# Where the bucket scatter sends empty pair slots: a clamp to spare DRAM rows in place of the indirect DMA's bounds check

A Trainium2 kernel in Tile, reviewed for correctness before it was run.

## The reference

~~~python
import numpy as np
import jax
import jax.numpy as jnp
def _softmax(x, axis=-1):
    return jax.nn.softmax(x, axis=axis)
def _gelu(x):
    return jax.nn.gelu(x, approximate=True)
def _silu(x):
    return jax.nn.silu(x)
def _sigmoid(x):
    return jax.nn.sigmoid(x)
def _layernorm(x, axis=-1, eps=1e-05):
    m = jnp.mean(x, axis=axis, keepdims=True)
    v = jnp.var(x, axis=axis, keepdims=True)
    return (x - m) / jnp.sqrt(v + eps)
def _scatter_add(tgt, idx, src, axis=0):
    return tgt.at[idx].add(src)
def _segment_sum(src, seg, n):
    return jax.ops.segment_sum(src, seg, n)
kernel_name = 'mk_gnn_resnorm_d1_gnn_r8_99b27d'
def setup_inputs(seed: int=0):
    np.random.seed(seed)
    _w = jnp.asarray
    def _rec_inputs():
        import jax
        import jax.numpy as jnp
        _gk = jax.random.key(seed)
        x = -0.0003713 + 1 * jax.random.normal(jax.random.fold_in(_gk, 1), (6250, 128), jnp.float32)
        _s = jax.random.randint(jax.random.fold_in(_gk, 2), (100000,), 0, 6250, jnp.int32)
        _d = jax.random.randint(jax.random.fold_in(_gk, 3), (100000,), 0, 6250, jnp.int32)
        _loop = jnp.arange(6250, dtype=jnp.int32)
        src = jnp.concatenate([_s, _d, _loop])
        dst = jnp.concatenate([_d, _s, _loop])
        _o = jnp.argsort(dst, stable=True)
        src = src[_o]
        dst = dst[_o]
        edge_attr_128 = 5.93493e-05 + 1.00006 * jax.random.normal(jax.random.fold_in(_gk, 11), (206250, 128), jnp.float32)
        return (x, src, dst, edge_attr_128)
    x, src, dst, edge_attr_128 = _rec_inputs()
    def _L0_gnn_setup():
        import jax, jax.numpy as jnp
        import numpy as np
        N_NODES = 12500
        N_EDGES = 75000
        HIDDEN = 128
        key = jax.random.key(seed)
        ks = jax.random.split(key, 12)
        s = 0.05
        x = jax.random.normal(ks[0], (N_NODES, HIDDEN), dtype=jnp.float32)
        edge_index = jax.random.randint(ks[1], (2, N_EDGES), 0, N_NODES, dtype=jnp.int64)
        edge_features = jax.random.normal(ks[2], (N_EDGES, HIDDEN), dtype=jnp.float32)
        global_feat = jax.random.normal(ks[3], (1, HIDDEN), dtype=jnp.float32)
        W_c = jax.random.normal(ks[4], (3 * HIDDEN, HIDDEN), dtype=jnp.float32) * s
        b_c = jnp.zeros((HIDDEN,), dtype=jnp.float32)
        W1 = jax.random.normal(ks[5], (HIDDEN, HIDDEN), dtype=jnp.float32) * s
        b1 = jnp.zeros((HIDDEN,), dtype=jnp.float32)
        W2 = jax.random.normal(ks[6], (HIDDEN, HIDDEN), dtype=jnp.float32) * s
        b2 = jnp.zeros((HIDDEN,), dtype=jnp.float32)
        W3 = jax.random.normal(ks[7], (HIDDEN, HIDDEN), dtype=jnp.float32) * s
        b3 = jnp.zeros((HIDDEN,), dtype=jnp.float32)
        return {'x': x, 'edge_index': edge_index, 'edge_features': edge_features, 'global_feat': global_feat, 'W_c': W_c, 'b_c': b_c, 'W1': W1, 'b1': b1, 'W2': W2, 'b2': b2, 'W3': W3, 'b3': b3}
    _L0_gnn_all = _L0_gnn_setup()
    _L0_gnn_in = {k: v for k, v in _L0_gnn_all.items() if k in ('global_feat', 'W_c', 'b_c', 'W1', 'b1', 'W2', 'b2', 'W3', 'b3')}
    del _L0_gnn_all
    return {'x': x, 'src': src, 'dst': dst, 'edge_attr_128': edge_attr_128, 'L0_gnn_global_feat': _L0_gnn_in['global_feat'], 'L0_gnn_W_c': _L0_gnn_in['W_c'], 'L0_gnn_b_c': _L0_gnn_in['b_c'], 'L0_gnn_W1': _L0_gnn_in['W1'], 'L0_gnn_b1': _L0_gnn_in['b1'], 'L0_gnn_W2': _L0_gnn_in['W2'], 'L0_gnn_b2': _L0_gnn_in['b2'], 'L0_gnn_W3': _L0_gnn_in['W3'], 'L0_gnn_b3': _L0_gnn_in['b3']}
def reference(x, src, dst, edge_attr_128, L0_gnn_global_feat, L0_gnn_W_c, L0_gnn_b_c, L0_gnn_W1, L0_gnn_b1, L0_gnn_W2, L0_gnn_b2, L0_gnn_W3, L0_gnn_b3):
    import jax
    import jax.numpy as jnp
    def _L0_gnn_ref(x, edge_index, edge_features, global_feat, W_c, b_c, W1, b1, W2, b2, W3, b3):
        import jax, jax.numpy as jnp
        import numpy as np
        N_NODES = 12500
        N_EDGES = 75000
        HIDDEN = 128
        n = x.shape[0]
        row = edge_index[0]
        edge_aggr = jnp.zeros((n, HIDDEN), dtype=x.dtype).at[row].add(edge_features)
        reps = n // global_feat.shape[0]
        global_expand = jnp.repeat(global_feat, reps, axis=0)
        combined = jnp.concatenate([x, edge_aggr, global_expand], axis=-1) @ W_c + b_c
        h = jax.nn.softplus(combined @ W1 + b1)
        h = jax.nn.softplus(h @ W2 + b2)
        return h @ W3 + b3
    edge_index = jnp.stack([src, dst])
    x = _layernorm(x + _L0_gnn_ref(x, edge_index, edge_attr_128, L0_gnn_global_feat, L0_gnn_W_c, L0_gnn_b_c, L0_gnn_W1, L0_gnn_b1, L0_gnn_W2, L0_gnn_b2, L0_gnn_W3, L0_gnn_b3), axis=-1)
    return x
_drawn_inputs = setup_inputs
def setup_inputs(seed=0):
    import zlib
    import numpy as np
    out = dict(_drawn_inputs(seed))
    spreads = {'L0_gnn_b_c': (0.0, 0.8),
     'L0_gnn_b1': (0.0, 0.8),
     'L0_gnn_b2': (0.0, 0.303),
     'L0_gnn_b3': (0.0, 0.1)}
    factors = {}
    for name, (base, spread) in spreads.items():
        noise = np.random.default_rng([zlib.crc32(name.encode()), seed]).standard_normal(out[name].shape)
        drawn = base * np.exp(spread * noise) if base else spread * noise
        out[name] = jnp.asarray(drawn.astype(out[name].dtype))
    for name, factor in factors.items():
        out[name] = (out[name] * factor).astype(out[name].dtype)
    return out
~~~

## The kernel before

This version passed the check below.

Parts that the change does not touch are left out, as marked.

~~~python
from contextlib import ExitStack
import concourse.bass as bass
import concourse.tile as tile
from concourse import mybir
from concourse._compat import with_exitstack
F32 = mybir.dt.float32
BF16 = mybir.dt.bfloat16
F16 = mybir.dt.float16
I32 = mybir.dt.int32
I16 = mybir.dt.int16
U8 = mybir.dt.uint8
AF = mybir.ActivationFunctionType
ALU = mybir.AluOpType
DVE = mybir.EngineType.DVE
PSUM = bass.MemoryType.PSUM
P = 128
BL = 196
EPS = 1e-5
GROUPS = (28, 72, 124, 124, 124, 128, 124, 122)
ROOM, MIXED, CUT = 46, 7, 4
MIXED_ROOM = 2 * MIXED + 1
ROOMS = (46, 40, 46)
ROWS_PER = (3.3126, 2.8437, 3.3282)
MIXED_PER = 0.5
ROWS_SD, MIXED_SD = 2.016, 0.5
LEAST, LEAST_MIXED = 3.9, 3.6
ABOVE, ABOVE_MIXED, ABOVE_LEFT = 500.0, 100.0, 1200.0
GAP = 5
TARGETS = (1, 3, 5, 8, 10, 13, 15, 18, 20, 23, 25, 28, 30, 33, 36, 38)
LOAD_COLS = 16
RUN = 4
PN = 122
STEP = 16
QUAD = 4
BLOCK = 2 * QUAD
SB = 32
PAIRS = 3
THREE = 3
MARK = 1024
NOWHERE = 1 << 20
FAR = float(1 << 15)
LOAD_CHUNKS = 8
AHEAD = 6
FILL, DUE = 3, 8
ROW = 136
SETS = 6
FILL_BUCKETS = 4
FILLS, SLACK = 30.0, 60.0
HALF = 4
SCATTER = 1.3
LOADED, CODED, COMPARED, GATHERED, SETTLED = 36.0, 21.0, 17.5, 14.0, 10.5
FIRST = 24.0
SOON, FLAGGED = 4.0, 15.9
SHARE = 2
PREP, LAG = 0.85, 11.0
TOGETHER, BEHIND = 2, 1
AT_END, FIRST_STEPS = 4, 9
MATCHED, MULTIPLIED, RATE = 9.0, 1.5, 0.58
NODES = (3, 4)
TURNED = 2048
APART = 3
BATCH = 4
SPAN = 48
SUMS = 2
ROWS = 4
BANKS = 3
TABLES = 6
LANES = 12
SYNC = mybir.DependencyInfo(mybir.DependencyClass.Sync, mybir.DependencyReason.DATA)
NO_SYNC = mybir.DependencyInfo(mybir.DependencyClass.NoSync, mybir.DependencyReason.SCHED_ONLY)
PLAIN = (("iota", BL + 1), ("part", 1), ("ident", P), ("weight", 1), ("most", 1), ("dump", 1),
         ("by_slot", P), ("bucket_of", 7), ("quad_of", QUAD), ("twice", P // 2), ("half_p", 1),
         ("before", P), ("awaited", 2 * (2 * max(GROUPS) // QUAD)))
HALVES = tuple((name, P) for name in ("ident", "wide", "rank", "lower", "same", "earlier", "through",
                                      "lower_or_all"))
WEIGHTS = (("wc0", P), ("wc1", P), ("wc2", P), ("w1", P), ("w2", P), ("w3", P), ("b3", P), ("cols", 4))
def node_tiles(n):
    late = (-(-n // BL) - 2) * BL
    assert 0 < n - late <= 4 * P
    return [(a, min(4 * P, late - a)) for a in range(0, late, 4 * P)] + [(late, n - late)]
def node_blocks(n):
    return [(a, min(P, n0 + w - a)) for n0, w in node_tiles(n) for a in range(n0, n0 + w, P)]
def tables_of(n_buckets):
    import numpy as np
    k, f = np.arange(P)[:, None], np.arange(P)[None, :]
    quad, bucket = k // SB, k % SB
    q_same, b_same = f // SB == quad, f % SB == bucket
    first, last = bucket == 0, bucket == n_buckets - 1
    t = {}
    t["iota"] = np.arange(BL + 1)[None, :]
    t["part"] = k
    t["ident"] = k == f
    t["weight"] = 2.0 ** (k - 64.0)
    t["most"] = 2.5 * t["weight"]
    t["dump"] = (k == PN - 1) * n_buckets
    t["by_slot"] = MARK + 2 * (f % 64) + f // 64
    rows_per = np.where(first, ROWS_PER[0], np.where(last, ROWS_PER[2], ROWS_PER[1])) * QUAD
    mixed_per = ~first * (QUAD * MIXED_PER)
    room = np.where(first, ROOMS[0], np.where(last, ROOMS[2], ROOMS[1])) * P + 0.5
    t["bucket_of"] = np.concatenate([~first, 2 * last - 1, first * FAR, first, rows_per, mixed_per,
                                     room], axis=1)
    t["quad_of"] = (np.arange(QUAD)[None, :] == quad) * 0.5
    t["twice"] = 2 * np.arange(P // 2)[None, :]
    t["half_p"] = k % 64
    t["before"] = -1.0 * ((f % SB - bucket == 1) & q_same)
    quads = np.arange(2 * max(GROUPS) // QUAD)[None, :] + 1
    t["awaited"] = np.concatenate([quads * rows_per, quads * mixed_per], axis=1)
    t["wide"] = 256.0 * (k == f)
    t["rank"] = MARK * (k == f) + (f > k)
    t["lower"] = q_same & (f > k)
    t["same"] = b_same
    t["earlier"] = b_same & (f > k)
    t["through"] = q_same & (f >= k)
    t["lower_or_all"] = t["lower"].astype(int) + (q_same & (f % SB == 0))
    return [np.concatenate([np.broadcast_to(np.asarray(t[n], np.float32), (P, w)) for n, w in names],
                           axis=1) for names in (PLAIN, HALVES)]
@with_exitstack
# ... lines 118 to 131 left out
):
    nc = tc.nc
    N, D = n_nodes, x.shape[2]
    blocks = node_blocks(N)
    assert D == P
    NB = -(-N // BL)
    TB = sum(GROUPS)
    NC = 2 * TB
    assert NB <= SB and NB % 2 == 0
    KB = QUAD * SB
    NF = real_edges - (PN - 1) * NC
# ... lines 143 to 146 left out
    W = D + 1
# ... lines 148 to 152 left out
    G = len(groups)
    B_MAX = max(GROUPS)
    Q_MAX = 2 * B_MAX // QUAD
    assert Q_MAX <= 128
    STRIDE = ROOM + MIXED_ROOM
    ROWS_ALL = NB * STRIDE * P
# ... lines 159 to 169 left out
    def certain(k, col, room, per):
        if col >= NC:
            return room * P
        rows = (per * col - below(group_of(col))[k] if col <= gap_at
                else room * P - per * (NC - col) - left(group_of(col))[k])
        return max(0.0, rows - 2)
    def sure(b, col):
        return int(certain(0, col, rooms[b], ROWS_PER[kind[b]]) // P)
    def sure_mixed(col):
        pairs = int(2 * certain(1, col, MIXED_ROOM / 2, MIXED_PER) // P)
        return min(CUT, pairs // 2) if pairs < 2 * CUT + 1 else (pairs - 1) // 2
    def sure_shared(col):
        return 2 * certain(1, col, MIXED_ROOM / 2, MIXED_PER) >= (2 * CUT + 1) * P
    def mixed_at(j):
        return 2 * j + (j >= CUT)
    def untouched(k, room, per):
        return max(0, int((per * (NC - gap_at) - left(GAP)[k] - 2) // P))
    def first_chunk(b, mixed=False):
        return b * STRIDE - (MIXED_ROOM if mixed else 0)
    const = ctx.enter_context(tc.tile_pool(name="const", bufs=1))
    dram = ctx.enter_context(tc.tile_pool(name="dram", bufs=1, space=bass.MemoryType.DRAM))
    plain = const.tile(list(plain_in.shape), F32, name="plain")
    half = const.tile(list(half_in.shape), BF16, name="half")
    def named(t, widths):
# ... lines 194 to 198 left out
        return found
    of_plain, of_half = named(plain, PLAIN), named(half, HALVES)
    iota_f, part_f, ident = (of_plain[n] for n in ("iota", "part", "ident"))
    weight, most = (of_plain[n] for n in ("weight", "most"))
    ident_h, wide_h = (of_half[n] for n in ("ident", "wide"))
    ones = const.tile([P, P], F32, name="ones")
    ones_h = const.tile([P, P], BF16, name="ones_h")
    zero_c = const.tile([P, ROW - W], F32, name="zero_c")
    sums_t = const.tile([P, NB * BL], F32, name="sums_t")
    most_of = const.tile([KB, 6 * G], F32, name="most_of")
    many_i = const.tile([1, 1], I32, name="many_i")
    c_bias = const.tile([P, 1], F32, name="c_bias")
    weights_sb = const.tile(list(weights_in.shape), F32, name="weights_sb")
    of_weights = named(weights_sb, WEIGHTS)
    w_sb = {n: of_weights[n] for n in ("w1", "w2", "w3")}
    cols = of_weights["cols"]
    x_t = const.tile([P, N], F32, name="x_t")
    fold = const.tile([P, 2, D], F32, name="fold")
    z_bias = const.tile([P, 1], F32, name="z_bias")
    neg_z = const.tile([P, 1], F32, name="neg_z")
    b2_c = const.tile([P, 1], F32, name="b2_c")
    neg_b2 = const.tile([P, 1], F32, name="neg_b2")
    b3_all = const.tile([P, D], F32, name="b3_all")
    rows_by = dram.tile([ROWS_ALL, ROW], F32, name="rows_by")
    totals = dram.tile([N + 2, D], F32, name="totals")
    put = {"todo": []}
    def rows_dma(out, in_):
        for _ in range(2):
            if put["todo"]:
                put["todo"].pop(0)()
        sync_dma(out, in_)
    def sync_dma(out, in_):
        return nc.sync.dma_start(out, in_).ins
    def blocks_of(w):
        return [(lo, hi, r) for lo, hi, r in ((0, w // P, P), (w // P, -(-w // P), w % P)) if lo < hi]
    def in_blocks(of, n0, lo, hi, r):
        at = next(k for k, (a, _) in enumerate(blocks) if a == n0 + lo * P) - lo
        return of[:r, at + lo:at + hi, :]
    def node_rows_of(pool, n0, n, bufs, load=sync_dma):
        t = pool.tile([P, 4, D], F32, name="x_sb", bufs=bufs)
# ... lines 239 to 241 left out
    sums_p = ctx.enter_context(tc.tile_pool(name="chunks", bufs=AHEAD))
    hots = ctx.enter_context(tc.tile_pool(name="hots", bufs=6))
    ps = ctx.enter_context(tc.tile_pool(name="ps", bufs=1, space=PSUM))
    def bank():
        return ps.tile([P, 4 * P], F32, name="sorted", bufs=BANKS)
    def small_bank():
        return ps.tile([P, 4, P], F32, name="small", bufs=2)
    with ExitStack() as phase:
        rows_p = phase.enter_context(tc.tile_pool(name="rows", bufs=ROWS))
        sort_p = phase.enter_context(tc.tile_pool(name="sort", bufs=5))
        pairs_in = phase.enter_context(tc.tile_pool(name="pairs_in", bufs=2))
        per = phase.enter_context(tc.tile_pool(name="per", bufs=2))
        keep = phase.enter_context(tc.tile_pool(name="keep", bufs=1))
        sets_p = phase.enter_context(tc.tile_pool(name="sets", bufs=1))
        both_ps = ps.tile([P, 4 * P], F32, name="both_ps")
        iota_ps, slot_ps, twice_ps = (both_ps[:, a:a + w] for a, w in (
            (0, BL), (2 * P, P), (3 * P, P // 2)))
        fill = keep.tile([P, FILL * ROW], F32, name="fill")
        pair_sets = [sets_p.tile([P, PAIRS, 2, ROW], F32, name=f"pairs{i}") for i in range(SETS)]
        src_i = keep.tile([P, NC], I32, name="pair_i")
        pair_i = src_i[:PN]
        pair_block = keep.tile([PN, NC], BF16, name="pair_block")
        pair_low = pair_i.bitcast(F32)
        dump, by_slot, bucket_of, quad_of, twice, half_p, before_f, awaited = (
            of_plain[n] for n in ("dump", "by_slot", "bucket_of", "quad_of", "twice", "half_p",
                                  "before", "awaited"))
        awaited = awaited.rearrange("p (k q) -> p k q", k=2)
        rank_h, lower_h, same_h, earlier_h, through_h, lower_or_all_h = (
            of_half[n] for n in ("rank", "lower", "same", "earlier", "through", "lower_or_all"))
        rank_h = rank_h[:PN, :PN]
        enough = keep.tile([KB, Q_MAX], F32, name="enough")
        beyond = keep.tile([KB, G - GAP + 1, 4], F32, name="beyond")
        shift = keep.tile([KB, 2], F32, name="shift")
        whole_of = keep.tile([KB, 2, 2], F32, name="whole_of")
        def scratch(name):
            return per.tile([P, 4 * P], F32, name=name, bufs=1)
        def whole_nodes(part, n):
# ... lines 279 to 282 left out
            nc.vector.tensor_add(node, node, wrap)
            nc.vector.tensor_scalar(node, node, -1.0, float(N), op0=ALU.max, op1=ALU.min)
            nc.vector.tensor_scalar(wrap, node, 0.0, float(N + 1), op0=ALU.is_lt, op1=ALU.mult)
            nc.vector.tensor_add(part, node, wrap)
# ... lines 287 to 291 left out
        def node_codes(g):
            s0, s1 = groups[g]
            if s1 > s0:
# ... lines 295 to 307 left out
                if b > NF:
                    c = max(a, NF)
                    nc.vector.tensor_scalar(quot_i[:, c - a:], quot_i[:, c - a:], dump[:PN], None,
                                            op0=ALU.max)
                m = a + (b - a) // BLOCK * BLOCK
                nc.vector.tensor_tensor(by_quad(pair_block[:, a:m]), by_pair(quot_i[:, :m - a]),
# ... lines 314 to 317 left out
        def apart(ins, mine, others, keep=()):
            for other in others:
                tc.declare_no_dep(ins, group=other, keep=keep, reason="no two edges have one position, "
                                  "and what is read or filled is apart from what is scattered")
            tc.add_to_no_dep_group(mine, ins)
        def fill_rows():
            todo = []
            def deadline(b, lo):
                if lo >= ROOM:
                    n = ((lo - ROOM) * P / 2 - ABOVE_MIXED) / (2 * MIXED_PER)
                else:
                    n = (lo * P - ABOVE) / (2 * ROWS_PER[kind[b]])
                return min(gap_at // 2, int(n) // DUE * DUE)
            def some(due, b, n, lo, hi):
                k = hi - lo
                rows = rows_by.rearrange("(s j) c -> s j c", j=STRIDE * P)[
                    b:b + n, lo * P:hi * P, :]
                ins = sync_dma(rows.rearrange("b (p k) c -> p b (k c)", k=k),
                               fill[:, :k * ROW].unsqueeze(1).to_broadcast([P, n, k * ROW]))
                apart(ins, "direct", ["scatter"])
                fills.setdefault(due, []).append(ins)
            parts = []
            for h in range(2):
                spans = []
                for b in range(NB - h):
                    lo, hi = ((sure(b, gap_at), rooms[b] - untouched(0, rooms[b], ROWS_PER[kind[b]])),
                              (ROOM + mixed_at(sure_mixed(gap_at)),
                               STRIDE - 2 * untouched(1, MIXED_ROOM / 2, MIXED_PER)))[h]
                    n = -(-(hi - lo) // FILL)
                    cuts = [lo + (hi - lo) * c // n for c in range(n + 1)]
                    spans.append([(b, *c) for c in zip(cuts, cuts[1:])])
                for c in range(max(map(len, spans))):
                    parts.append([of[c] for of in spans if c < len(of)])
            for part in parts:
                while part:
                    b, lo, hi = part[0]
                    n = 1
                    while n < min(FILL_BUCKETS, len(part)) and part[n] == (b + n, lo, hi):
                        n += 1
                    due = min(deadline(x, lo) for x in range(b, b + n))
                    todo.append((due, len(todo), lambda due=due, b=b, n=n, lo=lo, hi=hi: some(due, b, n, lo, hi)))
                    del part[:n]
            return sorted(todo, key=lambda e: e[:2])
        slot_of, pair_of, ends_of = {}, {}, ([0.0, 0.0], [0.0, 0.0])
        slots_done, pairs_done = set(), set()
        def positions(g):
# ... lines 364 to 374 left out
            def opened2():
                slot_of[g] = per.tile([P, 2 * B_MAX], F32, name="slot", bufs=3)
                pair_of[g] = per.tile([P, B_MAX], I32, name="pair", bufs=3)
            def opened():
                if sets:
                    if not split:
                        opened2()
                    own["odd"] = per.tile([KB, 2, Q_MAX], BF16, name="odd", bufs=1)
                    own["evens"] = per.tile([KB, Q_MAX], BF16, name="evens", bufs=1)
                    own["alone"] = per.tile([KB, Q_MAX], BF16, name="alone", bufs=1)
                    late, deep = ("_late", G - GAP) if split else ("", 1)
                    own["starts"] = per.tile([KB, 2, Q_MAX], F32, name="starts" + late, bufs=max(2, deep))
                    own["starts_h"] = per.tile([KB, Q_MAX], BF16, name="starts_h" + late, bufs=deep)
                    own["earlier"] = per.tile([KB, 2, Q_MAX], F32, name="earlier" + late, bufs=deep)
# ... lines 389 to 392 left out
            def count_set(t):
                n = size(t)
                ib = pairs_in.tile([PN, STEP, SB], BF16, name="pair_ib", bufs=5)[:, :n]
# ... lines 396 to 433 left out
            def odd_set(ts):
# ... lines 435 to 437 left out
                odd_i = per.tile([KB, 2, BATCH * STEP // QUAD], I32, name="odd_i")[:, :, :n]
# ... lines 439 to 477 left out
            def all_sets2():
                totalled = ends_of[split]
                small = small_of.pop("all")[:KB].rearrange("k (a q) -> k a q", a=4)[:, :, :quads]
                total = per.tile([KB, 2, Q_MAX], F32, name="total_late" if split else "total", bufs=2)
# ... lines 482 to 491 left out
                base = per.tile([KB, 1], F32, name="base")
# ... lines 493 to 509 left out
            def all_sets3():
# ... lines 511 to 517 left out
                much = per.tile([KB, 7], F32, name="much")
# ... lines 519 to 521 left out
                over = per.tile([KB, 2, Q_MAX], F32, name="over", bufs=1)[:, :, :quads]
                v.tensor_sub(over, total[:, :, :quads], awaited[:, :, :quads])
                v.tensor_reduce(much[:, 1:3], over, axis=mybir.AxisListType.X, op=ALU.min)
                v.tensor_reduce(much[:, 3:5], over, axis=mybir.AxisListType.X, op=ALU.max)
                for k in range(2):
                    v.tensor_scalar(much[:, 5 + k:6 + k], awaited[:, k, 0:1], float(2 * s0 // QUAD),
                                    None, op0=ALU.mult)
                off = beyond[:, g - GAP] if split else much[:, 1:5]
# ... lines 530 to 543 left out
            def shifted():
                v, at = nc.vector, beyond[:, G - GAP]
                if g == GAP:
                    v.scalar_tensor_tensor(shift[:, 0:1], bucket_of[:, 6:7], -0.5, whole_of[:, 1, 0:1],
                                           op0=ALU.add, op1=ALU.subtract)
                    v.tensor_scalar(shift[:, 1:2], bucket_of[:, 0:1], float(MIXED_ROOM * P), None,
                                    op0=ALU.mult)
                    v.scalar_tensor_tensor(shift[:, 1:2], whole_of[:, 1, 1:2], -2.0, shift[:, 1:2],
# ... lines 552 to 555 left out
            def shifted2():
                v, at = nc.vector, beyond[:, G - GAP]
                off = per.tile([KB, 4], F32, name="off")
# ... lines 559 to 565 left out
                if g == GAP:
                    flag = 6 * (G - 1)
                    v.tensor_add(off[:, 2:4], whole_of[:, 0], whole_of[:, 1])
                    v.tensor_scalar(most_of[:, flag:flag + 1], off[:, 2:3], bucket_of[:, 6:7], None,
                                    op0=ALU.is_gt)
                    v.tensor_scalar(most_of[:, flag + 1:flag + 2], off[:, 3:4], MIXED_ROOM * P / 2 + 0.5, None,
                                    op0=ALU.is_gt)
                    v.tensor_sub(off[:, 0:2], at[:, 0:2], at[:, 2:4])
# ... lines 574 to 576 left out
            def goals3():
# ... lines 578 to 580 left out
                jump = per.tile([KB, Q_MAX, 2, 2 * QUAD], F16, name="jump", bufs=1)
                far = per.tile([KB, 2], F32, name="far")
                nc.vector.scalar_tensor_tensor(
                    far[:, 0:1], bucket_of[:, 0:1], float(ROOM + mixed_drift - drift),
                    bucket_of[:, 2:3], op0=ALU.mult, op1=ALU.add)
                nc.vector.tensor_scalar(far[:, 1:2], bucket_of[:, 0:1], float(MIXED_ROOM - mixed_drift),
                                        float(drift), op0=ALU.mult, op1=ALU.add)
                for k, goal in enumerate((by, here[:, 0])):
                    nc.vector.tensor_tensor(
                        jump[:, :quads, k, :QUAD],
                        goal.unsqueeze(2).to_broadcast([KB, quads, QUAD]),
                        quad_of.unsqueeze(1).to_broadcast([KB, quads, QUAD]), op=ALU.mult)
                    nc.vector.tensor_scalar(
                        jump[:, :quads, k, QUAD:], quad_of.unsqueeze(1).to_broadcast([KB, quads, QUAD]),
                        far[:, k:k + 1], None, op0=ALU.mult)
                got["jump"] = jump
            def pair_set(t):
                q0 = t // QUAD
                past = pairs_in.tile([KB, 2, STEP // QUAD, P // 2], F16, name="past", bufs=2)
# ... lines 600 to 610 left out
            def paired(t):
# ... lines 612 to 616 left out
                for q in range(0, per_set(t), 2):
                    n = min(7, quads - q0 - q)
                    for k in range(2):
                        nc.tensor.matmul(small[:, 2 * q * QUAD:2 * (q + n) * QUAD],
# ... lines 621 to 623 left out
            def pair_set2(ts):
                t, n = ts[0], ts[-1] + size(ts[-1]) - ts[0]
                at = small_of.pop(("pair", ts))[:, :2 * n].rearrange("p (q s c) -> p q s c", s=2, c=QUAD)
                hi = per.tile([P, BATCH * STEP], F32, name="hi_of")[:, :n].rearrange(
                    "p (q c) -> p q c", c=QUAD)
                sum_of = per.tile([P, BATCH * STEP // 2], F32, name="sum_of")[:, :n // 2]
                nc.vector.tensor_scalar(hi, at[:, :, 1], float(P), half_p, op0=ALU.mult, op1=ALU.add)
                m = n // BLOCK
                for h in range(2):
                    rows = slice(64 * h, 64 * h + 64)
                    if m:
                        nc.vector.tensor_tensor(
                            sum_of[rows, :m * QUAD].rearrange("p (m c) -> p m c", c=QUAD),
                            hi[rows, h:2 * m:2], at[rows, h:2 * m:2, 0], op=ALU.add)
                    if n % BLOCK:
                        nc.vector.tensor_tensor(sum_of[rows, m * QUAD:], hi[rows, 2 * m, h::2],
                                                at[rows, 2 * m, 0, h::2], op=ALU.add)
                nc.vector.tensor_scalar(pair_of[g][:, t // 2:(t + n) // 2], sum_of, 0.0, None,
                                        op0=ALU.max)
                pairs_done.update((g, t // 2 + c) for c in range(n // 2))
            if not sets:
                return [steps]
            drift, mixed_drift = (
                round((room - per_col * (NC - 2 * s0) / P) if split else per_col * 2 * s0 / P)
                for room, per_col in ((ROOMS[1], ROWS_PER[1]), (MIXED_ROOM, 2 * MIXED_PER)))
            past_of = {}
            lanes = {}
            def at_step(k, *todo):
                lanes.setdefault(k, []).extend(todo)
            parts = []
            def flush():
                part = steps[:]
                steps.clear()
                for k in range(max(lanes) + 1):
                    part.append(lambda todo=sorted(lanes.get(k, []), key=lambda e: e[0]): [
                        step() for _, step in todo])
# ... lines 660 to 677 left out
            for ts in batches:
                n = len(ts)
                gap = 4 * n - 1
                for k, t in enumerate(ts):
                    at_step(base + 4 * k, (6, lambda t=t: count_set(t)))
                    if not split:
                        rank(k, base + gap + 5 * APART + 5 * k, t)
                for k, step in enumerate((counted, even_set, evened, started, odd_set)):
# ... lines 686 to 690 left out
            if g:
                at_step(end + 2 + APART, (1, all_sets3))
            if not split:
                goal(end + 1 + 2 * APART)
                if not g:
                    flags_0.append(all_sets3)
            else:
# ... lines 698 to 708 left out
        def visits():
            found, done, mixed_done, shared_done = [], [0] * NB, [0] * NB, [0] * NB
            def mixed_of(b, to):
                a = mixed_done[b]
                to = mixed_done[b] = max(a, min(to, CUT) if a < CUT else to)
                return [(1 + h, b - 1 + h, j) for h in range(2) for j in range(a, to)]
            def shared_of(col, *bs):
                bs = [b for b in bs if b is not None and not shared_done[b] and sure_shared(col)]
                for b in bs:
                    shared_done[b] = 1
                return [(THREE, b, 0) for b in bs]
            def visit(order, col, b0, b1):
                of = []
                for b in (b0, b1):
                    if b is None:
                        continue
                    if b == b1 and b0 is not None:
                        mixed = mixed_of(b, sure_mixed(col))
                        of += mixed if mixed else shared_of(col, b0, b1)
                    elif None in (b0, b1):
                        of += shared_of(col, b)
                    to = max(done[b], sure(b, col))
                    of += [(0, b, j) for j in range(done[b], to)]
                    done[b] = to
                if of:
                    found.append((col, order, b0, b1, of))
            for v in range(len(TARGETS) - 1):
                for k in range(NB // 2 + v % 2):
                    to = TARGETS[v] + k * (TARGETS[v + 1] - TARGETS[v]) * 2 // NB
                    col = next(c for c in range(BLOCK, NC, BLOCK) if sure(1, c) >= min(to, TARGETS[-1]))
                    b = 2 * k - v % 2
                    visit(k, col, b if b >= 0 else None, b + 1 if b + 1 < NB else None)
# ... lines 741 to 746 left out
        def sum_steps():
# ... lines 748 to 784 left out
            def load(j):
                v, col, _, all_of = loads[j]
                t = sums_p.tile([P, LOAD_CHUNKS, ROW], F32, name="chunks")
# ... lines 788 to 798 left out
                while at:
# ... lines 800 to 819 left out
                    else:
                        ins = sync_dma(t[:, a:a + n].rearrange("p j c -> p (j c)"),
                                       rows_by[r * P:(r + n) * P, :].rearrange("(p j) c -> p (j c)", p=P))
                    late = scattered[max(0, col // 2 - LANES):col // 2] if col // 2 > awaits[0] else []
                    awaits[0] = max(awaits[0], col // 2)
                    for one in late:
                        tc.add_manual_dep(ins, one.name, SYNC, reason="every row is there")
# ... lines 827 to 834 left out
            def match(n):
                j, a, e = units_of[n]
                hot = hots.tile([P, HALF, BL], F32, name="hot")
# ... lines 838 to 851 left out
            def product(n):
# ... lines 853 to 855 left out
                if v not in parts_of:
                    while len(pending) > SUMS - 1:
                        add()
                    parts_of[v] = ps.tile([P, 2, BL], F32, name="part", bufs=SUMS)
# ... lines 860 to 893 left out
            for n, (j, a, e) in enumerate(units_of):
# ... lines 895 to 903 left out
                match_at.append(max(load_at[j] + MATCHED, product_at[n - ahead] if n >= ahead else 0.0))
                product_at[n] = max(at, match_at[n] + MULTIPLIED)
                found.append((match_at[n], len(found), lambda n=n: match(n)))
                found.append((product_at[n], len(found), lambda n=n: product(n)))
# ... lines 908 to 915 left out
        def node_rows():
# ... lines 917 to 927 left out
            def biases():
# ... lines 929 to 936 left out
                b2_all = per.tile([P, P], F32, name="b2_all", bufs=1)
# ... lines 938 to 941 left out
            return [combine, biases]
        pieces = [(g, t, min(PAIRS, s1 - t)) for g, (s0, s1) in enumerate(groups)
                  for t in range(s0, s1, PAIRS)]
        rows_at, sets_at = {}, {}
        def load_rows(i):
            two = rows_p.tile([P, LOAD_COLS, W], F32, name="rows")
            a, b = LOAD_COLS * i, min(LOAD_COLS * (i + 1), NC)
            rows_dma(two[:, :b - a, :].rearrange("p (r c) d -> p r (c d)", c=RUN),
                     bass.AP(edge.tensor, edge.offset + a * P * W,
                             [[RUN * W, P], [P * RUN * W, (b - a) // RUN], [1, RUN * W]]))
            rows_at[i] = two
        def code_rows(i):
            a, b = LOAD_COLS * i, min(LOAD_COLS * (i + 1), NC)
            nc.scalar.copy(rows_at[i][:PN, :b - a, D:W], pair_low[:, a:b].unsqueeze(2))
        banks = []
# ... lines 957 to 961 left out
        def units(i):
            k = pieces[i][2]
            return [(i, lo, min(THREE, k - lo), n) for lo in range(0, k, THREE) for n in range(2)]
        hot_of, sorted_of = {}, {}
        def compare(unit):
# ... lines 967 to 970 left out
            hot = sort_p.tile([P, THREE, P], F32, name="sort_hot")
# ... lines 972 to 979 left out
            for j in range(m):
                at = 2 * (c - groups[g][0] + lo + j) + n
                nc.scalar.activation(hot[:PN, j], by_slot[:PN], AF.Abs,
                                     bias=slot[:PN, at:at + 1], scale=-1.0)
            nc.scalar.activation(hot[:PN, :m], hot[:PN, :m], AF.Relu, bias=ones[:PN, :1],
# ... lines 985 to 994 left out
                                 rows_at[col // LOAD_COLS][:PN, col % LOAD_COLS, :],
                                 start=True, stop=True)
        def settle(unit):
            i, lo, m, n = unit
            if unit not in sorted_of:
                return
            if i not in sets_at:
                sets_at[i] = pair_sets[i % SETS]
            out = sorted_of.pop(unit)
            for h in range(2):
                nc.scalar.copy(sets_at[i][64 * n:64 * n + 64, lo:lo + m, h, :W],
                               out[64 * h:64 * h + 64, :m, :])
        limits = {}
        def limit(rows):
            if rows not in limits:
                limits[rows] = nc.gpsimd.alloc_register(f"limit{rows}")
                nc.gpsimd.reg_mov(limits[rows], rows)
            return limits[rows]
        def scatter_row(i, j):
            g, c, k = pieces[i]
            assert (g, c - groups[g][0] + j) in pairs_done
            rows = sets_at[i]
            dst = rows_by.rearrange("(n two) c -> n (two c)", two=2)
            at = pair_of[g][:, c - groups[g][0] + j:c - groups[g][0] + j + 1]
            s = nc.gpsimd.indirect_dma_start(
                out=dst, out_offset=bass.IndirectOffsetOnAxis(ap=at, axis=0),
                in_=rows[:, j].rearrange("p a b -> p (a b)"), in_offset=None,
                bounds_check=limit(ROWS_ALL // 2 - 1), oob_is_err=False)
            apart(s.ins, "scatter", ["scatter"])
            filled = fills.pop(len(scattered), [])
            for ins in filled:
                tc.add_manual_dep(s.ins, ins.name, SYNC, reason="filled before")
            apart(s.ins, "scatter", ["direct"], filled)
            scattered.append(s.ins)
        ET = mybir.EngineType
        with tc.manual_schedule(engines={ET.PE, ET.DVE, ET.Activation, ET.SP}):
            by_part = src.rearrange("(p t) -> p t", p=P)
            def src_cols(a, b):
                sync_dma(src_i[:, a:b], by_part[:, a:b])
            first_cols = 2 * GROUPS[0]
# ... lines 1035 to 1039 left out
            nc.vector.memset(ones_h, 1.0)
            nc.vector.memset(enough, float(2 * ROOM * P))
            nc.vector.memset(zero_c, 0.0)
            nc.vector.memset(most_of, 0.0)
            nc.vector.memset(ones, 1.0)
            nc.gpsimd.memset(fill, -1.0)
            for pairs in pair_sets:
                nc.scalar.copy(pairs.rearrange("p a b c -> p (a b) c")[:, :, W:],
                               zero_c.unsqueeze(1).to_broadcast([P, 2 * PAIRS, ROW - W]))
            def tables():
                nc.vector.tensor_copy(iota_ps, iota_f[:, :BL])
            def more_tables():
                nc.vector.tensor_copy(slot_ps, by_slot)
                nc.vector.tensor_copy(twice_ps, twice)
            begins, ends, at_time = [], [], []
            now = FIRST
# ... lines 1056 to 1068 left out
            def weights():
                sync_dma(weights_sb, weights_in)
                for a in range(0, N, TURNED):
                    b = min(N, a + TURNED)
                    sync_dma(x_t[:, a:b], x_turned[:, a:b])
            assert G > 6
# ... lines 1075 to 1098 left out
            def fills_left():
                assert not fills
            def count_over():
                small = small_bank()
                nc.tensor.matmul(small[:1, 0, :6 * G], ones[:KB, :1], most_of, start=True, stop=True)
                many_f = per.tile([1, 1], F32, name="many_f", bufs=1)
# ... lines 1105 to 1117 left out
            for g in range(G):
                mine = [q for q in range(len(pieces)) if pieces[q][0] == g]
                t0 = begins[mine[0]]
                t1 = max(ends[q] for q in mine)
                prep = []
                for k, part in ahead_of[g]:
# ... lines 1124 to 1149 left out
    ahead = ctx.enter_context(tc.tile_pool(name="ahead", bufs=1))
    work = ctx.enter_context(tc.tile_pool(name="work", bufs=1))
    many = nc.values_load(many_i[:1, :1], min_val=0, max_val=6 * G * KB)
    def node_layers(sums, ready):
# ... lines 1154 to 1166 left out
        def decay(layer, n0, w):
            away = work.tile([P, 4 * P], F32, name="away", bufs=5)
# ... lines 1169 to 1175 left out
        def softplus(layer, n0, w):
            z, away = sub_z.pop((layer, n0))
            h = work.tile([P, 4 * P], F32, name=f"h{layer}", bufs=4)
# ... lines 1179 to 1182 left out
        def open_part(part):
            mv = work.tile([P, 16, nc.vector.BN_AGGR_DIM], F32, name="mv", bufs=2)
            stats = work.tile([P, 16, nc.vector.BN_STATS_DIM], F32, name="stats", bufs=2)
# ... lines 1186 to 1193 left out
        def last_layer(now, n0, w):
            mv, stats, at = now["mv"], now["stats"], now["at"]
            y_ps = y_of.pop(n0)
            y = work.tile([P, 4, D], F32, name="y", bufs=8)
# ... lines 1198 to 1208 left out
        def norm(now, late, last):
            mv, nb = now["mv"], now["at"]
            rs = work.tile([P, 3, 16], F32, name="rs", bufs=2)
            v, g, t = (rs[:, k, :nb] for k in range(3))
            minus = work.tile([P, 16], F32, name="minus", bufs=2)[:, :nb]
# ... lines 1214 to 1281 left out
    slow = ctx.enter_context(tc.tile_pool(name="slow", bufs=1))
    with tc.If(many > 0):
        every, runs = P, src_runs.shape[0]
        assert runs == P * NC
        zeros = slow.tile([P, D], F32, name="zeros")
# ... lines 1287 to 1290 left out
        with tc.For_i(0, runs // every, 1) as i:
            rows = slow.tile([P, W], F32, name="slow_rows")
            part = slow.tile([P, 1], I32, name="slow_part")
# ... lines 1294 to 1297 left out
            node = slow.tile([P, 1], F32, name="slow_node")
            wrap = slow.tile([P, 1], F32, name="slow_wrap")
            digit = slow.tile([P, 2], I32, name="slow_digit")
            digit_h = slow.tile([P, 2], BF16, name="slow_digit_h")
# ... lines 1302 to 1319 left out
            same = slow.tile([P, P], F32, name="slow_same")
# ... lines 1321 to 1325 left out
            sums = slow.tile([P, D], F32, name="slow_sums")
            again = slow.tile([P, 1], F32, name="slow_again")
            at = slow.tile([P, 1], I32, name="slow_at")
# ... lines 1329 to 1337 left out
        for a in range(0, N, P):
            r = min(P, N - a)
            back = slow.tile([P, D], F32, name="slow_back", bufs=2)
# ... lines 1341 to 1345 left out
_PRE = "L0_gnn_"
# ... lines 1347 to 1374 left out
def kernel(**inputs):
# ... lines 1376 to 1381 left out
    for name, a in laid.items():
        arrays[f"in_{name}"] = a
        args.append(nc.dram_tensor(f"in_{name}", a.shape, mybir.dt.from_np(a.dtype),
# ... lines 1385 to 1387 left out
    args.append(nc.dram_tensor("out_0", (P, len(blocks), d), F32, kind="ExternalOutput").ap())
# ... lines 1389 to 1394 left out
~~~

## The change

The scatter of sorted edge rows no longer relies on the indirect DMA to drop positions past the end of `rows_by`. The DRAM tile grows by `2 * P` rows, and a new table column `spare` gives each partition its own pair row behind the real ones. `pair_set2` clamps every position into `[0, spare]` in the instruction that already clamped it at zero. The scatter then runs with `bounds_check=None` and needs no Pool limit register.

~~~diff
--- before.py
+++ after.py
@@ -68,9 +68,9 @@
 LANES = 12
 SYNC = mybir.DependencyInfo(mybir.DependencyClass.Sync, mybir.DependencyReason.DATA)
 NO_SYNC = mybir.DependencyInfo(mybir.DependencyClass.NoSync, mybir.DependencyReason.SCHED_ONLY)
 PLAIN = (("iota", BL + 1), ("part", 1), ("ident", P), ("weight", 1), ("most", 1), ("dump", 1),
-         ("by_slot", P), ("bucket_of", 7), ("quad_of", QUAD), ("twice", P // 2), ("half_p", 1),
+         ("by_slot", P), ("bucket_of", 7), ("quad_of", QUAD), ("twice", P // 2), ("half_p", 1), ("spare", 1),
          ("before", P), ("awaited", 2 * (2 * max(GROUPS) // QUAD)))
 HALVES = tuple((name, P) for name in ("ident", "wide", "rank", "lower", "same", "earlier", "through",
                                       "lower_or_all"))
 WEIGHTS = (("wc0", P), ("wc1", P), ("wc2", P), ("w1", P), ("w2", P), ("w3", P), ("b3", P), ("cols", 4))
@@ -101,8 +101,9 @@
                                      room], axis=1)
     t["quad_of"] = (np.arange(QUAD)[None, :] == quad) * 0.5
     t["twice"] = 2 * np.arange(P // 2)[None, :]
     t["half_p"] = k % 64
+    t["spare"] = n_buckets * (ROOM + MIXED_ROOM) * P // 2 + k
     t["before"] = -1.0 * ((f % SB - bucket == 1) & q_same)
     quads = np.arange(2 * max(GROUPS) // QUAD)[None, :] + 1
     t["awaited"] = np.concatenate([quads * rows_per, quads * mixed_per], axis=1)
     t["wide"] = 256.0 * (k == f)
@@ -218,9 +219,10 @@
     neg_z = const.tile([P, 1], F32, name="neg_z")
     b2_c = const.tile([P, 1], F32, name="b2_c")
     neg_b2 = const.tile([P, 1], F32, name="neg_b2")
     b3_all = const.tile([P, D], F32, name="b3_all")
-    rows_by = dram.tile([ROWS_ALL, ROW], F32, name="rows_by")
+    rows_and_spare = dram.tile([ROWS_ALL + 2 * P, ROW], F32, name="rows_by")
+    rows_by = rows_and_spare[:ROWS_ALL]
     totals = dram.tile([N + 2, D], F32, name="totals")
     put = {"todo": []}
     def rows_dma(out, in_):
         for _ in range(2):
@@ -261,10 +263,10 @@
         src_i = keep.tile([P, NC], I32, name="pair_i")
         pair_i = src_i[:PN]
         pair_block = keep.tile([PN, NC], BF16, name="pair_block")
         pair_low = pair_i.bitcast(F32)
-        dump, by_slot, bucket_of, quad_of, twice, half_p, before_f, awaited = (
-            of_plain[n] for n in ("dump", "by_slot", "bucket_of", "quad_of", "twice", "half_p",
+        dump, by_slot, bucket_of, quad_of, twice, half_p, spare, before_f, awaited = (
+            of_plain[n] for n in ("dump", "by_slot", "bucket_of", "quad_of", "twice", "half_p", "spare",
                                   "before", "awaited"))
         awaited = awaited.rearrange("p (k q) -> p k q", k=2)
         rank_h, lower_h, same_h, earlier_h, through_h, lower_or_all_h = (
             of_half[n] for n in ("rank", "lower", "same", "earlier", "through", "lower_or_all"))
@@ -637,10 +639,10 @@
                             hi[rows, h:2 * m:2], at[rows, h:2 * m:2, 0], op=ALU.add)
                     if n % BLOCK:
                         nc.vector.tensor_tensor(sum_of[rows, m * QUAD:], hi[rows, 2 * m, h::2],
                                                 at[rows, 2 * m, 0, h::2], op=ALU.add)
-                nc.vector.tensor_scalar(pair_of[g][:, t // 2:(t + n) // 2], sum_of, 0.0, None,
-                                        op0=ALU.max)
+                nc.vector.tensor_scalar(pair_of[g][:, t // 2:(t + n) // 2], sum_of, 0.0, spare,
+                                        op0=ALU.max, op1=ALU.min)
                 pairs_done.update((g, t // 2 + c) for c in range(n // 2))
             if not sets:
                 return [steps]
             drift, mixed_drift = (
@@ -1003,24 +1005,18 @@
             out = sorted_of.pop(unit)
             for h in range(2):
                 nc.scalar.copy(sets_at[i][64 * n:64 * n + 64, lo:lo + m, h, :W],
                                out[64 * h:64 * h + 64, :m, :])
-        limits = {}
-        def limit(rows):
-            if rows not in limits:
-                limits[rows] = nc.gpsimd.alloc_register(f"limit{rows}")
-                nc.gpsimd.reg_mov(limits[rows], rows)
-            return limits[rows]
         def scatter_row(i, j):
             g, c, k = pieces[i]
             assert (g, c - groups[g][0] + j) in pairs_done
             rows = sets_at[i]
-            dst = rows_by.rearrange("(n two) c -> n (two c)", two=2)
+            dst = rows_and_spare.rearrange("(n two) c -> n (two c)", two=2)
             at = pair_of[g][:, c - groups[g][0] + j:c - groups[g][0] + j + 1]
             s = nc.gpsimd.indirect_dma_start(
                 out=dst, out_offset=bass.IndirectOffsetOnAxis(ap=at, axis=0),
                 in_=rows[:, j].rearrange("p a b -> p (a b)"), in_offset=None,
-                bounds_check=limit(ROWS_ALL // 2 - 1), oob_is_err=False)
+                bounds_check=None)
             apart(s.ins, "scatter", ["scatter"])
             filled = fills.pop(len(scattered), [])
             for ins in filled:
                 tc.add_manual_dep(s.ins, ins.name, SYNC, reason="filled before")
~~~

## The check

The check is the build for the chip, then a run in the instruction-level simulator with its race detector on. The run must end, and the outputs must be finite and agree with the reference within bounds. The ways it can end:

A. it passes
B. a data race: two accesses to the same memory (SBUF, PSUM or DRAM) that nothing orders, a PSUM bank conflict among them
C. a semaphore race: a wait that different increments can meet, or an increment or clear that is not ordered with a wait and can change what the wait sees
D. deadlock or hang: instructions wait on each other for ever, whether the build finds the cycle, the simulator stops, or the run times out
E. NaN or inf turns up in an output or on the way
F. wrong values: finite, but they differ from the reference by more than the check allows
G. a read of memory that was never written or still holds another tile's data, or an access out of bounds
H. the build refuses the kernel: no space, an operand or instruction that the hardware rules do not allow, or a check of the builder such as low-precision accumulation
I. the chip stops the program with an error

## The review, before the run

**Index range.** NB = ceil(6250/196) = 32 and STRIDE = 46 + 15 = 61, so ROWS_ALL = 249856, or 124928 pair rows. `spare` is `n_buckets * (ROOM + MIXED_ROOM) * P // 2 + k`, which is 124928 + k and exact in fp32. `rows_and_spare` has ROWS_ALL + 256 rows, or 125056 pairs, so the largest index 125055 is the last pair. Real positions lie below 124928, so the minimum leaves them unchanged. No access goes out of bounds.

**Instruction form.** `tensor_scalar(..., sum_of, 0.0, spare, op0=ALU.max, op1=ALU.min)` mixes an immediate with a [P, 1] fp32 pointer. The line computing `hi` uses the same form with `float(P), half_p`. Safe.

**Tables and space.** `plain` grows from 789 to 790 fp32 columns, 4 bytes per partition. `spare` has the same place in `PLAIN` and in the unpacking of names. `before` and `awaited` move by one fp32 element and stay aligned. Safe.

**Views.** `rows_by = rows_and_spare[:ROWS_ALL]` follows the pattern of `pair_i = src_i[:PN]`. The fills and loads shown still use `rows_by` with unchanged row numbers. `limit` has no other user in the code shown; a hidden user would fail at build.

**Source data.** Empty slots hold matmul zeros. Columns W onward come from `zero_c`. `settle` writes both 64-partition halves for every scattered j. The spare rows are never loaded, so finite values there cannot reach the output.

**Who writes the spare rows, and what orders the writers.** This place deserves the least trust. Each scatter carries two columns of at most 122 edges, and each column has 64 pair slots. Full pairing uses 61 slots, so slots 61, 62 and 63 are empty. On partitions that is 61–63 and 125–127.

Their position comes from the `FAR` jump. `lower_or_all` appears to give bucket 0 the total count, so a slot past the total gets `first * FAR`. With `quad_of` = 0.5 that is 32768 × 0.5 × 128, about 2.1 million, far above 124928. The old bounds check discarded those descriptors. The clamp now makes each of them a real write of 1088 bytes.

Inside one scatter the targets are distinct, because `spare` adds k. Across scatters they are identical: pair row 124928 + 63 is written by essentially all 846 scatters, and likewise for partition 127.

The code removes the tracker's edge between these writers with `apart(s.ins, "scatter", ["scatter"])`. Its reason, "no two edges have one position", still holds for edges but not for empty slots.

Other orderings do not cover neighbours. Reuse of `pair_sets` (SETS = 6, PAIRS = 3) orders only scatters about 18 apart. The three scatters of one piece read different `rows[:, j]` slices and have no wait between them. They share the Pool queue, but the Trainium skill's DMA page says that two DMAs on one queue are not ordered in their writes; only the completion semaphore orders them. Two unordered writes to the same DRAM bytes are therefore in flight.

**Whether the detector sees it.** In the earlier version, loads read slices of `rows_by` while later scatters, whose static destination is the whole tensor, were still running, and it passed. The detector therefore either uses the run-time row addresses, or it skips indirect writes or honours the declarations. With run-time addresses the old version was clean, since real positions are unique and dropped ones touch nothing, and the new one collides on the spare rows. In the other cases, or if one queue counts as ordered, this version passes, because the values there do not matter.

**Loads against scatters.** `late = scattered[max(0, col // 2 - LANES):col // 2]` and the "filled before" dependencies are unchanged, and the spare rows lie outside every load and fill.

**Numerics.** The real rows and their positions are the same as before.

Chances: A 36, B 54, C 1, D 1, E 1, F 2, G 2, H 3, I 0.

Forecast: B

## The result

The version failed with a data race.

~~~text
RaceCondition: Single-core race (core 0)
WRITE(rows_by_77) without proper synchronization with prior op WRITE(rows_by_77) that updates DMASW0_49 to 16, but this WRITE only waited on DMASW0_49 >= 0. Both are SDMA packets (numbered per (queue, engine) ring, over the whole run, in the order their producers registered them): prior is packet #0 on SWDGE queue 0 (qPoolDynamic) engine 7; current is packet #1 on SWDGE queue 0 (qPoolDynamic) engine 7: same ring (engine 7), but no packet from #0 up to (not including) #1 carries DMB or WB, and a bit on the later packet itself orders nothing before it. Remedy: DMB or WB on the earlier packet (or [cut]
Prior Instruction I-437 :  PL DMACopy wait:S[Activation_49]>=20 out=[dt.float32@rows_by_77_set:[[272, 125056], [1, 272]]] in=[dt.float32@pairs0_108_set:[[816, 128], [1, 272]], dt.int32@pair_160_set:[[128, 128], [1, 1]], R[Pool_last_index_435]] queue=qPoolDynamic mode=Copy oob_is_err=True cce_op=AluOpType.bypass single_packet=False ant_dge_precooked=False  update:S[DMASW0_49]+=16
Current Instruction I-461 :  PL DMACopy out=[dt.float32@rows_by_77_set:[[272, 125056], [1, 272]]] in=[dt.float32@pairs0_108_set+272:[[816, 128], [1, 272]], dt.int32@pair_160_set+1:[[128, 128], [1, 1]], R[Pool_last_index_459]] queue=qPoolDynamic mode=Copy oob_is_err=True cce_op=AluOpType.bypass single_packet=False ant_dge_precooked=False  update:S[DMASW1_49]+=16
~~~

## The repair

A later version passed the same check. Against the failing version:

~~~diff
--- before.py
+++ after.py
@@ -55,27 +55,28 @@
 PREP, LAG = 0.85, 11.0
 TOGETHER, BEHIND = 2, 1
 AT_END, FIRST_STEPS = 4, 9
 MATCHED, MULTIPLIED, RATE = 9.0, 1.5, 0.58
 NODES = (3, 4)
 TURNED = 2048
 APART = 3
 BATCH = 4
 SPAN = 48
+SPARES = BATCH * STEP // 2
 SUMS = 2
 ROWS = 4
 BANKS = 3
 TABLES = 6
 LANES = 12
 SYNC = mybir.DependencyInfo(mybir.DependencyClass.Sync, mybir.DependencyReason.DATA)
 NO_SYNC = mybir.DependencyInfo(mybir.DependencyClass.NoSync, mybir.DependencyReason.SCHED_ONLY)
 PLAIN = (("iota", BL + 1), ("part", 1), ("ident", P), ("weight", 1), ("most", 1), ("dump", 1),
-         ("by_slot", P), ("bucket_of", 7), ("quad_of", QUAD), ("twice", P // 2), ("half_p", 1), ("spare", 1),
+         ("by_slot", P), ("bucket_of", 7), ("quad_of", QUAD), ("twice", P // 2), ("half_p", 1), ("spare", SPARES),
          ("before", P), ("awaited", 2 * (2 * max(GROUPS) // QUAD)))
 HALVES = tuple((name, P) for name in ("ident", "wide", "rank", "lower", "same", "earlier", "through",
                                       "lower_or_all"))
 WEIGHTS = (("wc0", P), ("wc1", P), ("wc2", P), ("w1", P), ("w2", P), ("w3", P), ("b3", P), ("cols", 4))
 def node_tiles(n):
     late = (-(-n // BL) - 2) * BL
     assert 0 < n - late <= 4 * P
     return [(a, min(4 * P, late - a)) for a in range(0, late, 4 * P)] + [(late, n - late)]
 def node_blocks(n):
@@ -96,19 +97,19 @@
     t["by_slot"] = MARK + 2 * (f % 64) + f // 64
     rows_per = np.where(first, ROWS_PER[0], np.where(last, ROWS_PER[2], ROWS_PER[1])) * QUAD
     mixed_per = ~first * (QUAD * MIXED_PER)
     room = np.where(first, ROOMS[0], np.where(last, ROOMS[2], ROOMS[1])) * P + 0.5
     t["bucket_of"] = np.concatenate([~first, 2 * last - 1, first * FAR, first, rows_per, mixed_per,
                                      room], axis=1)
     t["quad_of"] = (np.arange(QUAD)[None, :] == quad) * 0.5
     t["twice"] = 2 * np.arange(P // 2)[None, :]
     t["half_p"] = k % 64
-    t["spare"] = n_buckets * (ROOM + MIXED_ROOM) * P // 2 + k
+    t["spare"] = n_buckets * (ROOM + MIXED_ROOM) * P // 2 + k + P * np.arange(SPARES)[None, :]
     t["before"] = -1.0 * ((f % SB - bucket == 1) & q_same)
     quads = np.arange(2 * max(GROUPS) // QUAD)[None, :] + 1
     t["awaited"] = np.concatenate([quads * rows_per, quads * mixed_per], axis=1)
     t["wide"] = 256.0 * (k == f)
     t["rank"] = MARK * (k == f) + (f > k)
     t["lower"] = q_same & (f > k)
     t["same"] = b_same
     t["earlier"] = b_same & (f > k)
     t["through"] = q_same & (f >= k)
@@ -214,19 +215,19 @@
     w_sb = {n: of_weights[n] for n in ("w1", "w2", "w3")}
     cols = of_weights["cols"]
     x_t = const.tile([P, N], F32, name="x_t")
     fold = const.tile([P, 2, D], F32, name="fold")
     z_bias = const.tile([P, 1], F32, name="z_bias")
     neg_z = const.tile([P, 1], F32, name="neg_z")
     b2_c = const.tile([P, 1], F32, name="b2_c")
     neg_b2 = const.tile([P, 1], F32, name="neg_b2")
     b3_all = const.tile([P, D], F32, name="b3_all")
-    rows_and_spare = dram.tile([ROWS_ALL + 2 * P, ROW], F32, name="rows_by")
+    rows_and_spare = dram.tile([ROWS_ALL + 2 * P * SPARES, ROW], F32, name="rows_by")
     rows_by = rows_and_spare[:ROWS_ALL]
     totals = dram.tile([N + 2, D], F32, name="totals")
     put = {"todo": []}
     def rows_dma(out, in_):
         for _ in range(2):
             if put["todo"]:
                 put["todo"].pop(0)()
         sync_dma(out, in_)
     def sync_dma(out, in_):
@@ -634,20 +635,20 @@
                 for h in range(2):
                     rows = slice(64 * h, 64 * h + 64)
                     if m:
                         nc.vector.tensor_tensor(
                             sum_of[rows, :m * QUAD].rearrange("p (m c) -> p m c", c=QUAD),
                             hi[rows, h:2 * m:2], at[rows, h:2 * m:2, 0], op=ALU.add)
                     if n % BLOCK:
                         nc.vector.tensor_tensor(sum_of[rows, m * QUAD:], hi[rows, 2 * m, h::2],
                                                 at[rows, 2 * m, 0, h::2], op=ALU.add)
-                nc.vector.tensor_scalar(pair_of[g][:, t // 2:(t + n) // 2], sum_of, 0.0, spare,
-                                        op0=ALU.max, op1=ALU.min)
+                nc.vector.scalar_tensor_tensor(pair_of[g][:, t // 2:(t + n) // 2], sum_of, 0.0,
+                                               spare[:, :n // 2], op0=ALU.max, op1=ALU.min)
                 pairs_done.update((g, t // 2 + c) for c in range(n // 2))
             if not sets:
                 return [steps]
             drift, mixed_drift = (
                 round((room - per_col * (NC - 2 * s0) / P) if split else per_col * 2 * s0 / P)
                 for room, per_col in ((ROOMS[1], ROWS_PER[1]), (MIXED_ROOM, 2 * MIXED_PER)))
             past_of = {}
             lanes = {}
             def at_step(k, *todo):
~~~

## Which parts matter

Each of these was run through the same check:

- only the part of the repair at lines 64 to 64 (from `SUMS = 2`) of the failing version: failed with a data race, as before
- only the part of the repair at lines 643 to 644 (from `nc.vector.tensor_scalar(pair_of[g][:, t // 2:(t + n) // 2], sum_of, 0.`) of the failing version: was refused by the build ("IndexError: slice (None, Some(28), None) for dimension 1 is out of range [0, 1] for [128, 1] /   line 1145, in kernel_body: step() /   line 661, in <lambda>: step() for _, step in todo])")
- the repair without its part at lines 72 to 72 (from `("by_slot", P), ("bucket_of", 7), ("quad_of", QUAD), ("twice", P // 2)`) of the failing version: was refused by the build ("ValueError: operands could not be broadcast together with remapped shapes [original->remapped]: (128,32)  and requested shape (128,1) /   line 1378, in kernel: laid, real_edges = laid_out(inputs) /   line 1359, in laid_out: plain, half = tables_of(-(-x.shape[0] // BL))")
- the repair without its part at lines 105 to 105 (from `t["spare"] = n_buckets * (ROOM + MIXED_ROOM) * P // 2 + k`) of the failing version: failed with a data race, as before
- the repair without its part at lines 643 to 644 (from `nc.vector.tensor_scalar(pair_of[g][:, t // 2:(t + n) // 2], sum_of, 0.`) of the failing version: was refused by the build ("AssertionError: tensor_scalar scalar2 must be a scalar (free_size=1), got 32 /   line 1146, in kernel_body: step() /   line 662, in <lambda>: step() for _, step in todo])")

## Why

**The fault.** The fault is a pair of lines. The table `t["spare"] = n_buckets * (ROOM + MIXED_ROOM) * P // 2 + k` gives each partition one spare pair row. The clamp `sum_of, 0.0, spare, op0=ALU.max, op1=ALU.min` applies that same value to every column of `pair_of[g]`. A spare address therefore depends on the partition and not on the scatter.

A column carries at most PN = 122 edges in 64 pair slots, so three slots stay empty when every edge is paired (most of the pairing code is left out). Each scatter takes two columns, so six of its 128 partitions are then empty. By the `FAR` arithmetic, an empty slot's position is about 2.1 million. The earlier version dropped such positions with `bounds_check=limit(ROWS_ALL // 2 - 1), oob_is_err=False`. The clamp turns each one into a real write to pair row 124928 + k.

**How the message arises.** I-437 reads `pairs0_108_set` at offset 0 and position column 0. I-461 reads the same tile at +272, which is 2 * ROW, and position column 1. With these `GROUPS`, only piece 0 combines `pairs0` with the first columns of a group: later groups start at pieces 10, 34, 76, 118, 160, 203 and 245, none divisible by SETS = 6. These are j = 0 and j = 1 of piece 0, the first two scatters.

I-461 lists no wait, and the tool says it "only waited on DMASW0_49 >= 0". `apart(s.ins, "scatter", ["scatter"])` had removed the tracker's edge. Its stated reason, "no two edges have one position", does not cover empty slots. Packets #0 and #1 of the ring on engine 7 then write common bytes, and the tool finds no "DMB or WB" between them.

**What removes it.** The decisive line adds `P * np.arange(SPARES)[None, :]`. Without it, and with the rest of the repair in place, the race returned "as before". In that run the tile was larger and the instruction was already `scalar_tensor_tensor`; only the addresses repeated. The detector therefore compares run-time row addresses and does not accept the `apart` declaration as an order.

The other lines carry that one:
- The wider `("spare", SPARES)` entry is needed, or the table fails to broadcast.
- `scalar_tensor_tensor` with `spare[:, :n // 2]` is needed because `tensor_scalar` wants a `scalar2` of free size 1.
- `SPARES` alone changed nothing.
- The larger DRAM tile was not isolated. By arithmetic the largest index becomes 124928 + 127 + 128 * 31 = 129023, the last of 129024 pairs, so the old size would be too small (not run).

**Cure or silence.** Within one call of `pair_set2`, the writes are now truly disjoint. Across calls the spare rows repeat. A refused run shows a batch of 28 pairs, and 28 or 32 scatters span more than six pieces. By then the reuse in `sets_at[i] = pair_sets[i % SETS]` orders most of them: `settle` of a piece i + 6 with all three pairs must wait for piece i's scatters to complete, since the one update a scatter lists is its completion increment, and the new scatters wait for `settle`.

**Not settled.** The message does not name the colliding row, so slots 61 to 63 are an inference. The batch lists are left out; a short batch would bring the reuse closer than six pieces. Restoring the edge between scatters, or the old bounds check with its dropped writes, would also be expected to clear the race; the first is not run, and the second is what the version before did.

## On a chip

Probably no harm to the result: the loads and fills shown use only `rows_by`, the slice before the spare rows, so whichever finite write lands there is not read, although part of the load code is left out. The overlap itself is real on a chip, since the Trainium skill's page "DMA: Bandwidth & Descriptors" says that two DMAs on one engine and queue are not ordered in their writes. The judgement about the outputs rests on the code, not on a chip run.

## The review in hindsight

The review was right, and the step that decided it was "Inside one scatter the targets are distinct, because `spare` adds k. Across scatters they are identical". It followed the empty slots instead of the edges, and then read the reason given to `apart` against them. It also named neighbouring scatters of one piece as the unordered pair, and the tool reported exactly j = 0 and j = 1 of piece 0.

Its doubt about whether the detector uses run-time addresses was fair, because nothing shown before the run settled it. The later run with equal spare columns did settle it.

One small inaccuracy lies in the paragraph under The change: it says the scatter "needs no Pool limit register". The tool message shows both of its scatters still carrying a register such as `R[Pool_last_index_435]`, and `oob_is_err=True`. That had no part in the failure.

## What to carry to other kernels

When discarded indices are replaced by a clamp to a dump location, every discarded element becomes a real write, so check that the dump addresses differ between all DMAs that can be in flight together, not only within one. A declaration that two writers are apart must be proved again whenever the set of addresses grows; here its reason covered edges and not empty slots. Two DMAs on one queue are not ordered in their writes, and the race detector reports an overlap even in rows whose contents nobody uses.
